# A change to a kernel

A Trainium2 kernel in raw Bass. Each change is traced through the code before it is run; then its result is given, and at the end why.

## The inputs

From the reference program:

~~~python
kernel_name = 'mk_gnn_preln_d4_gnn_r8_0139c0'
~~~

The reference program's inputs, by name, type and shape:

~~~text
x: float32 [12500, 64]
src: int32 [212500]
dst: int32 [212500]
edge_attr_16: float32 [212500, 16]
edge_attr_64: float32 [212500, 64]
L0_gnn_We_w: float32 [64, 64]
L0_gnn_We_b: float32 [64]
L0_gnn_eps: float32 [1, 1]
L0_gnn_W1: float32 [64, 128]
L0_gnn_b1: float32 [128]
L0_gnn_W2: float32 [128, 64]
L0_gnn_b2: float32 [64]
L1_gnn_W_m1: float32 [144, 64]
L1_gnn_b_m1: float32 [64]
L1_gnn_W_m2: float32 [64, 64]
L1_gnn_b_m2: float32 [64]
L1_gnn_W_u1: float32 [128, 64]
L1_gnn_b_u1: float32 [64]
L1_gnn_W_u2: float32 [64, 64]
L1_gnn_b_u2: float32 [64]
L1_gnn_gamma: float32 [64]
L1_gnn_beta: float32 [64]
L2_gnn_theta_w: float32 [64, 64]
L2_gnn_theta_b: float32 [64]
L2_gnn_phi_w: float32 [64, 64]
L2_gnn_phi_b: float32 [64]
L3_gnn_ws0: float32 [64, 128]
L3_gnn_wn0: float32 [64, 128]
L3_gnn_b0: float32 [128]
L3_gnn_ws1: float32 [128, 128]
L3_gnn_wn1: float32 [128, 128]
L3_gnn_b1: float32 [128]
L3_gnn_ws2: float32 [128, 64]
L3_gnn_wn2: float32 [128, 64]
L3_gnn_b2: float32 [64]
~~~

## The kernel

This version passes the check below. Parts that the changes do not touch are left out, as marked.

~~~python
import numpy as np
import concourse.bass as bass
from concourse import mybir
from contextlib import ExitStack
N = 12500
E = 212500
D = 64
H = 128
P = 128
LN_EPS = 1e-5
U = 16
HALF = U // 2
NT = -(-E // (P * U)) * U
# ... lines 14 to 23 left out
CHUNKS = -(-N // P)
ROWS = CHUNKS * P
COLS = ROWS + P
C7 = 7
NLOOP = CHUNKS // C7
NC = C7 * P
NF = C7 * D
assert C7 * NLOOP == CHUNKS
def tiles_before(k, ahead=0):
    return min(-(-(NC * (k + 1) + E - N) // P) - ahead, -(-E // P) - ahead)
# ... lines 34 to 46 left out
PACK = dict(ident=(128, 128), iota=(128, 128), wet=(64, 128), w1=(64, 128), b1=(128, 1), w2=(128, 64), b2=(128, 64),
# ... lines 48 to 50 left out
            sb1=(128, 128), wn1=(128, 128), wns2=(128, 128), sb2=(128, 64), zero=(128, 1), index=(128, 1))
AT = {}
# ... lines 53 to 56 left out
def gnn(nc, x_in, src_in, dst_in, next_in, dstrow_in, prevrow_in, ea_in, ef_in, pack_in, out):
    ctx = ExitStack()
    with ctx:
# ... lines 60 to 64 left out
        table = [nc.dram_tensor(f"table{k}", (ROWS, w), F32).ap() for k, w in enumerate(widths)]
        table_nm = [t.rearrange("(p c) f -> p (c f)", p=P) for t in table]
# ... lines 67 to 73 left out
        agg = sb("agg", [P, COLS])
        big = sb("big", [P, COLS])
        x_nm = sb("x_nm", [P, CHUNKS * D])
        h_nm = sb("h_nm", [P, CHUNKS * D])
# ... lines 78 to 85 left out
        W = sb("W", [P, WCOLS])
# ... lines 87 to 94 left out
        def w(name):
            r, c = PACK[name]
            return W[0:r, AT[name]:AT[name] + c]
# ... lines 98 to 104 left out
        def bank(b, n=512, o=0, rows=P):
            return PS[0:rows, b * 512 + o:b * 512 + o + n]
        def n3(ap):
            return ap.rearrange("p (c f) -> p c f", c=C7)
        msg_f, rest, S_f = arena[:, 0:U * H], arena[:, U * D:AR - U * P], arena[:, AR - U * P:AR]
        S = S_f.rearrange("p (t w) -> p t w", t=U)
# ... lines 111 to 124 left out
        class Pass:
            def __init__(self, k, name, rows):
# ... lines 127 to 134 left out
                self.added = sem(f"{name}_added")
        PL0, PL1, PL2, PL3a, PL3b, PL3c = (Pass(k, n, r) for k, (n, r) in enumerate(
# ... lines 137 to 140 left out
        for ps, n in ((PL3a, "l3a"), (PL3b, "l3b"), (PL3c, "l3c")):
# ... lines 142 to 145 left out
        PL2.used = sem("l2_used")
# ... lines 147 to 150 left out
        def late_slots(ps, who, stages, eng, body, tiles, more, behind=0):
            for stage in stages:
                stage.start(eng, who)
            at = ps.late
            for k in range(NLOOP + more):
                if k < NLOOP:
                    to = slot_at(k, ps.end)
                    if behind:
                        to = to + behind if to < ps.end else NT
                    tiles(at, to)
                    at = to
                body(k)
        def all_stored(eng, stage):
            for h in range(2):
                eng.wait_ge(late_stored[stage][h], NLOOP // 2 * (32 if stage is BT else 16))
        def turn_of(k, late):
            return k - late if 0 <= k - late < NLOOP else None
# ... lines 168 to 187 left out
        def row_turn(eng, ps, who, q, h, between=None):
# ... lines 189 to 224 left out
        def pool_gathers(pool, ps, used, unit, count=NIT):
# ... lines 226 to 258 left out
        def dve_s(dve, ps, i, column, js, numbers=None):
# ... lines 260 to 264 left out
        def dve_add(dve, ps, b, i, js, first=0):
            for j in js:
                dve.wait_ge(ps.summed, i * U + j + 1 + U)
                dve.wait_ge(ps.added, i * U + j + 4)
                win = agg[0:ps.rows, bass.ds(b[first + j], P)]
                dve.tensor_tensor(out=win, in0=acc_slot(j, ps.rows), in1=win, op=ALU.add).then_inc(ps.added, 1)
# ... lines 271 to 303 left out
        win = big[:, 0:U * D].rearrange("p (t f) -> p t f", t=U)
        rel_all = big[:, U * D:U * D + HALF * P].bitcast(BF16).rearrange("p (h e) -> p h e", h=2)
        gap = big[:, 2 * U * P:2 * U * P + 4 * P]
        ST = big[:, 3 * U * P:3 * U * P + HALF * P].rearrange("p (t e) -> p t e", t=HALF)
        neg_col = w("index")
        relrow_f = h_nm[:, 2 * NT + NT // 2:3 * NT].bitcast(BF16)
        mask_f = h_nm[:, 2 * NT:2 * NT + NT // 2].bitcast(BF16)
# ... lines 311 to 315 left out
        class Stage:
            def __init__(self, name, on=None, turns=NLOOP, **steps):
                self.steps = {who: names.split() for who, names in steps.items()}
                on = on or {}
                self.sem = {who: on[who].sem[who] if who in on else sem(f"{name}_{who}") for who in steps}
                self.base = {who: on[who].end[who] if who in on else 0 for who in steps}
                self.end = {who: self.base[who] + (turns + 1) * len(names) for who, names in self.steps.items()}
                self.told = {who: 0 for who in steps}
            def start(self, eng, who):
                if who in self.sem:
                    eng.sem_inc(self.sem[who], len(self.steps[who]))
            def done(self, ins, who, name):
                names = self.steps[who]
                assert names[self.told[who] % len(names)] == name, (who, name)
                self.told[who] += 1
                ins.then_inc(self.sem[who], 1)
            def after(self, eng, i, *whos):
                for what in whos:
                    who, name = what.rstrip("<").split(".")
                    k = len(self.steps[who])
                    ahead = 0 if what.endswith("<") else k
                    eng.wait_ge(self.sem[who], i * k + self.base[who] + ahead + self.steps[who].index(name) + 1)
        def skewed(eng, who, stages, body, count=NLOOP):
# ... lines 339 to 348 left out
        NORM = "{0}sum {0}centred {0}sumsq {0}var {0}rstd {0}normed"
        AX0 = Stage("ax0", turns=NLOOP // 2, dve=NORM.format("") + " tab", act="squared std")
        AX1 = Stage("ax1", turns=NLOOP // 2, dve=NORM.format("") + " tab", act="squared std", sp="stored")
        AY = Stage("ay", turns=NLOOP // 2, pe="HT0 HT1", act="hT0 hT1")
        B0 = Stage("b0", pe="Z", act="zT zero", on=dict(pe=AY, act=AX0))
        B1 = Stage("b1", pe="O", dve="x", on=dict(dve=AX0))
        BY = Stage("by", dve="sum centred")
        BV = Stage("bv", act="squared std", dve="sumsq var rstd normed", on=dict(act=AX1, dve=AX1))
        BT = Stage("bt", pe="HT TAB", act="hT hT2 tab_even tab", on=dict(act=AY))
        C0 = Stage("c0", pe="H1T RU", act="hc hc2 agT h1T h1T2 rT rT2", pool="zero hb", on=dict(pe=B0, act=B0))
        C1 = Stage("c1", pe="O", act="vsquared vstd", dve="v0 v " + NORM.format("v"), pool="scaled shifted x",
                   on=dict(pe=B1, act=BV, dve=B1))
        CY = Stage("cy", act="squared std", dve="sum centred sumsq var rstd normed2 normed", on=dict(act=BT, dve=BV))
        CT = Stage("ct", pe="HT THPH", act="hT hT2", on=dict(pe=BT))
        CU = Stage("cu", act="tab", dve="diff", sp="stored")
        D0 = Stage("d0", act="aggc zero", on=dict(act=C0))
        D1 = Stage("d1", pe="T", dve="y keep kept", on=dict(pe=C0, dve=C1))
        DY = Stage("dy", dve="sum centred", on=dict(dve=CY))
        DV = Stage("dv", act="squared std", dve="sumsq var rstd normed", on=dict(act=C1))
# ... lines 368 to 378 stand in the diff
        tb2_f = arena[:, AR - NC:AR]
        tb2 = tb2_f.rearrange("p (h c f) -> p h c f", h=2, c=C7)
        hc, xc, sq, hs, tb, vv = (n3(a) for a in (hc_f, xc_f, sq_f, hs_f, tb_f, v_f))
        a_xc, a_sq, a_hs, a_tb = (a.rearrange("p (h c f) -> p h c f", h=2, c=C7) for a in carve(*[2 * NF] * 4))
        a_tb_f = arena[:, 6 * NF:8 * NF]
        aggc, kept = uT, zT[:, 0:NF]
        at_b = [U * P * 3 + HALF * P, NC, NF, NF, 4 * P, NC, NC]
        b_zT, b_xc_f, b_sq_f, b_hT, *b_tab = (big[:, sum(at_b[:k]):sum(at_b[:k + 1])] for k in range(1, len(at_b)))
        b_xc, b_sq = n3(b_xc_f), n3(b_sq_f)
        d_hT, d_keep_f = arena[:, U * D + sum(at_d):U * D + sum(at_d) + NC], arena[:, U * D + sum(at_d) + NC:U * D + sum(at_d) + NC + NF]
        d_xc_f, d_aggc = W[:, AT["wet"]:AT["wet"] + NF], big[0:D, (NLOOP - 1) * NC:NLOOP * NC]
        d_xc, d_keep = n3(d_xc_f), n3(d_keep_f)
        z_f, zs_f, zT3, *zr_f = (h_nm[:, k * NC:(k + 1) * NC] for k in range(5))
        late_tb_f = [h_nm[:, 5 * NC + k * NF:5 * NC + (k + 1) * NF] for k in range(2)]
        late_v_f = h_nm[:, 0:NF]
        zr = [n3(a) for a in zr_f]
        def nf(i):
            return bass.ds(i * NF, NF)
        def ncol(i):
            return bass.ds(i * NC, NC)
        NA = C7 // 2 * P + P
        NB = NC - NA
        OA = NA // P * D
        (c_hc, c_uT, c_r, c_xc_f, c_sq_f, c_hs_f, c_hT, c_tb_f, c_v_f, c_vn_f, c_h1, c_xv_f, c_sv_f, c_hb_f, c_deg
         ) = carve(NF, NC, NA, NF, NF, NF, NA, NF, NF, NF, NA, NF, NF, NF, P)
        c_xc, c_sq, c_hs, c_tb, c_v, c_vn, c_xv, c_sv, c_hb = (
            n3(a) for a in (c_xc_f, c_sq_f, c_hs_f, c_tb_f, c_v_f, c_vn_f, c_xv_f, c_sv_f, c_hb_f))
# ... lines 406 to 409 left out
        def halves():
            return [(0, 512), (512, NC)]
        def chunk(c, n=P):
            return slice(c * n, (c + 1) * n)
        s_tab = {lp: sem(f"rows_stored{n}") for n, lp in enumerate((AX1, CU))}
        d_stored = sem("d_stored")
        late_stored = {lp: [sem(f"late_stored{n}_{h}") for h in range(2)] for n, lp in enumerate((BT, E2, F4))}
        block = ctx.enter_context(nc.Block())
        @block.sync
        def _(sp):
# ... lines 420 to 423 left out
            for k, a in enumerate((dst_in, next_in, dstrow_in, prevrow_in, dst_in[0:1, :].to_broadcast([P, NT]))):
                sp.dma_start(big[:, k * NT:(k + 1) * NT].bitcast(I32), a).then_inc(s_load, 16)
            barrier(sp, "sp")
            def store_loop(lp, what, src, dst, n, count=NLOOP):
# ... lines 428 to 434 left out
            store_loop(AX1, "dve.tab", a_tb_f, table_nm[0], 2 * NF, NLOOP // 2)
# ... lines 436 to 459 left out
            sp.dma_start(dst_dram[ROWS:ROWS + P, :], agg[:, ROWS:ROWS + D]).then_inc(s_mask, 16)
# ... lines 461 to 482 left out
            def windows_in(i, h):
# ... lines 484 to 486 left out
                sp.dma_start(rel_all[:, h, :], rel_dram[0:1, bass.ds((i * 2 + h) * HALF * P, HALF * P)]
                             .to_broadcast([P, HALF * P])).then_inc(rel_in_sem[h], 16)
# ... lines 489 to 506 left out
            sp.dma_start(deg_dram[0:1, :], agg[D:D + 1, 0:ROWS]).then_inc(s_load, 16)
            sp.wait_ge(s_load, 8 * 16)
            sp.dma_start(c_deg[0:CHUNKS, :], deg_dram[0, :].rearrange("(c p) -> c p", p=P)).then_inc(s_load, 16)
# ... lines 510 to 512 left out
            def mask_in(i, h):
                sp.wait_ge(scanned, i * 4 + h * 2 + 2)
                sp.dma_start(mask[:, h, :], mask_dram[0:1, bass.ds((i * 2 + h) * HALF * P, HALF * P)]
                             .to_broadcast([D, HALF * P])).then_inc(mask_in_sem[h], 16)
# ... lines 517 to 522 left out
            for i in range(LATE0 // U, NIT):
                for h in range(2):
                    mask_in(i, h)
                if i == LATE0 // U:
                    sp.wait_ge(PL2.used, LATE0 + U)
# ... lines 528 to 544 left out
            def store(stage, what, n, src, dst, width):
                stage.after(sp, n, what)
                sp.dma_start(dst[:, n * width:(n + 1) * width], src).then_inc(late_stored[stage][n % 2], 16)
# ... lines 548 to 560 left out
            for n in range(NLOOP):
                GX.after(sp, n, "dve.x")
                sp.dma_start(out[:, n * NF:(n + 1) * NF], x_nm[:, n * NF:(n + 1) * NF]).then_inc(out_stored, 16)
            sp.wait_ge(out_stored, 16 * NLOOP)
            barrier(sp, "sp")
        @block.gpsimd
        def _(pool):
# ... lines 568 to 572 left out
            pool.memset(agg[D:P, :], 0.0).then_inc(s_zero, 1)
            pool.memset(agg[0:D, ROWS:COLS], 0.0).then_inc(s_zero, 1)
# ... lines 575 to 592 left out
                    C0.done(pool.tensor_copy(agg[0:D, ncol(k)], w("zero")[0:D].to_broadcast([D, NC])), "pool", "zero")
# ... lines 594 to 608 left out
            pool.wait_ge(d_stored, 16 * NLOOP)
# ... lines 610 to 618 left out
        def _(act):
            def copy(lp, i, name, dst, src, *waits, func=ACT.Copy, **kw):
                lp.after(act, i, *waits)
                lp.done(act.activation(dst, src, func, **kw), "act", name)
# ... lines 623 to 646 left out
            def split_copy(lp, i, name, dst, b, *waits, **kw):
                copy(lp, i, name, dst[:, 0:NB], bank(b, NB), *waits, **kw)
# ... lines 649 to 654 left out
            def slot_b(k):
# ... lines 656 to 664 left out
                if (n := turn_of(k, 4)) is not None:
                    if n > 1:
                        act.wait_ge(late_stored[BT][n % 2], 32 * (n // 2))
                    tab = b_tab[n % 2]
# ... lines 669 to 673 left out
                    act.dma_start(table_nm[1][:, n * NF:(n + 1) * NF], tab[:, 0:NF]).then_inc(late_stored[BT][n % 2], 16)
# ... lines 675 to 685 left out
            def spread_tiles(i, g):
# ... lines 687 to 693 left out
                act.activation(ST[:, g % 2 * 4:g % 2 * 4 + 4, :], gap.rearrange("p (t e) -> p t e", t=4), ACT.Relu,
                               bias=1.0, scale=-1.0).then_inc(spread, 1)
# ... lines 696 to 717 left out
            def loop_c(k, x, v, y, t, u):
                n, m, r = k - 1, k - 2, k - 3
                if x:
                    hk = n3(h_nm[:, nf(k)])
                    copy(C0, k, "hc", n3(c_hc)[:, 0::2, :], hk[:, 0:NA // P, :], "pe.H1T<")
                    copy(C0, k, "hc2", n3(c_hc)[:, 1::2, :], hk[:, NA // P:C7, :])
                    copy(C0, k, "agT", c_uT[0:D + 1], agg[0:D + 1, ncol(k)], "pe.RU<")
                if u:
                    CT.after(act, k - 4, "pe.THPH")
                    copy(CU, k - 4, "tab", c_tb, n3(bank(0, NC))[:, :, 0:D], "sp.stored<", "dve.diff<")
                if t:
                    split_copy(CT, r, "hT", c_hT, 3, "pe.HT", "pe.THPH<")
                if x:
                    split_copy(C0, k, "h1T", c_h1, 2, "pe.H1T", "pe.RU<")
                if v:
                    copy(C1, n, "vsquared", c_sv_f, c_xv_f, "dve.vcentred", func=ACT.Square)
                if y:
                    copy(CY, m, "squared", c_sq_f, c_xc_f, "dve.centred", func=ACT.Square)
                if x:
                    if v:
                        C1.after(act, n, "pe.O")
                    split_copy(C0, k, "rT", c_r, 4, "pe.RU", func=ACT.Relu, bias=w("bu1"))
                if v:
                    copy(C1, n, "vstd", stat1[:, 3], stat1[:, 2], "dve.vvar", func=ACT.Sqrt)
                if y:
                    copy(CY, m, "std", stat[:, 3], stat[:, 2], "dve.var", func=ACT.Sqrt)
            skewed(act, "act", (C0, C1, CY, CT, CU), loop_c)
            def back_copy(n, h, b):
                act.wait_ge(back_t, n + 3)
                act.wait_ge(PL2.summed, n * 4 + 12)
                act.activation(back[:, h, :], bank(b, 4 * D), ACT.Copy).then_inc(back_sb, 1)
            act.sem_inc(back_sb, 2)
            with act.Fori(0, LATE0 // U) as i:
                for g in range(4):
                    back_copy(i * 4 + g, g % 2, 4 + g % 2)
            def late_backs(frm, to):
                for n in range(frm // 4, to // 4):
                    if n > LATE0 // 4:
# ... lines 756 to 778 stand in the diff
            act.wait_ge(d_stored, 16 * NLOOP)
            barrier(act, "act")
            def row_pass(ps):
                row_numbers_in(act, "act", 0, 0)
                row_numbers_in(act, "act", 1, 1)
                with act.Fori(0, QUADS) as q:
                    for h in range(2):
                        row_turn(act, ps, "act", q, h)
                row_numbers_done(act, ps, "act")
            def no_tiles(frm, to):
                pass
            row_pass(PL3a)
            def cleared(stage, n):
                copy(stage, n, "zero", agg[:, n * NC:(n + 1) * NC], w("zero").to_broadcast([P, NC]), "pe.M")
            def features_e(n):
                E1.after(act, n, "dve.sum")
                if n > 1:
                    E2.after(act, n - 1, "pe.ZT<")
                    act.wait_ge(late_stored[E2][n % 2], 16 * (n // 2))
                copy(E2, n, "z", zr_f[n % 2], zs_f, func=ACT.Relu)
# ... lines 799 to 804 stand in the diff
                if k < NLOOP and (n := turn_of(k, 1)) is not None:
# ... lines 806 to 812 stand in the diff
                F1.after(act, n, "dve.sum")
                if n > 1:
                    F2.after(act, n - 1, "pe.ZT<")
                copy(F2, n, "z", zr_f[n % 2], zs_f, func=ACT.Relu)
            def slot_f(k):
                if k >= NLOOP and (n := turn_of(k, 1)) is not None:
# ... lines 819 to 826 stand in the diff
                    copy(F3, n, "zT", zT3, bank(2, NC), "pe.BOTH<")
                if k < NLOOP and (n := turn_of(k, 1)) is not None:
                    features_f(n)
                if (n := turn_of(k, 1)) is not None:
                    cleared(F1, n)
            late_slots(PL3b, "act", (F1, F2, F3, F4), act, slot_f, no_tiles, 4)
            barrier(act, "act")
            row_pass(PL3c)
            barrier(act, "act")
        @block.vector
        def _(dve):
            count = [0]
            def setup(ins):
                count[0] += 1
                ins.then_inc(s_setup, 1)
                dve.wait_ge(s_setup, count[0])
            def chain(lp, i, name, ins):
                lp.done(ins, "dve", name)
                lp.after(dve, i, "dve." + name)
            def norm_centre(lp, i, src, pre="", xc=xc, stat=stat):
                chain(lp, i, pre + "sum", dve.reduce_sum(stat[:, 0], src, AX.X))
                chain(lp, i, pre + "centred", dve.scalar_tensor_tensor(
                    out=xc, in0=stat[:, 0].to_broadcast([P, C7, D]), scalar=-1.0 / D, in1=src, op0=ALU.mult,
                    op1=ALU.add))
            def norm_var(lp, i, pre="", sq=sq, stat=stat):
                lp.after(dve, i, f"act.{pre}squared")
                chain(lp, i, pre + "sumsq", dve.reduce_sum(stat[:, 1], sq, AX.X))
                chain(lp, i, pre + "var", dve.tensor_scalar(stat[:, 2], stat[:, 1], 1.0 / D, LN_EPS, ALU.mult, ALU.add))
            def norm_scale(lp, i, dst, pre="", relu=True, xc=xc, stat=stat):
                rstd = stat[:, 1]
                lp.after(dve, i, f"act.{pre}std")
                chain(lp, i, pre + "rstd", dve.reciprocal(rstd, stat[:, 3]))
                if relu:
                    ins = dve.scalar_tensor_tensor(out=dst, in0=xc, scalar=0.0, in1=rstd.to_broadcast([P, C7, D]),
                                                   op0=ALU.max, op1=ALU.mult)
                else:
                    ins = dve.tensor_tensor(dst, xc, rstd.to_broadcast([P, C7, D]), ALU.mult)
                chain(lp, i, pre + "normed", ins)
            def bcast(name, n=D):
                return w(name).rearrange("p (c f) -> p c f", c=1).to_broadcast([P, C7, n])
            dve.wait_ge(s_load_x, 2 * 16)
            setup(dve.tensor_scalar(one_eps[:, :], w("eps"), 1.0, None, ALU.add))
# ... lines 869 to 871 left out
            with dve.Fori(0, NLOOP // 2) as k:
                two = [(h, lp, st, n3(x_nm[:, nf(k * 2 + h)])) for h, lp, st in ((0, AX0, stat), (1, AX1, stat1))]
# ... lines 874 to 880 left out
                for h, lp, _, _ in two:
                    AX1.after(dve, k, "sp.stored<")
                    chain(lp, k, "tab", dve.tensor_tensor(a_tb[:, h], a_hs[:, h], bcast("we_b"), ALU.add))
            dve.wait_ge(s_load, 7 * 16)
            dst, nxt, dstrow, prevrow, base_b = (big[:, k * NT:(k + 1) * NT].bitcast(I32) for k in range(5))
            f0, f1 = big[:, 5 * NT:6 * NT], big[:, 6 * NT:7 * NT]
            rel_f, m_f = h_nm[:, 0:NT], h_nm[:, NT:2 * NT]
            hi_i, lo_i = f0.bitcast(I32), f1.bitcast(I32)
            setup(dve.tensor_scalar(hi_i, src_idx[:, 0:NT], 7, None, ALU.logical_shift_right))
            setup(dve.tensor_scalar(lo_i, src_idx[:, 0:NT], P - 1, None, ALU.bitwise_and))
            setup(dve.scalar_tensor_tensor(out=src_idx[:, 0:NT], in0=lo_i, scalar=float(CHUNKS), in1=hi_i,
                                           op0=ALU.mult, op1=ALU.add))
            setup(dve.tensor_tensor(rel_f, dst, base_b, ALU.subtract))
            setup(dve.tensor_copy(rel[:, 0:NT], rel_f))
            barrier(dve, "dve")
            def late_adds(ps):
                def tiles(frm, to):
                    for t in range(frm, to):
                        if t == frm or t % U == 0:
                            n = min(U - t % U, to - t)
                            b, t0 = dve_bases(slice(ps.first + t, ps.first + t + n)), t
                        dve.wait_ge(ps.summed, min(t // 4 * 4 + 4, ps.end) + U)
                        dve.wait_ge(ps.added, t + 4)
                        win = agg[0:ps.rows, bass.ds(b[t - t0], P)]
                        dve.tensor_tensor(out=win, in0=late_slot(t, ps.rows), in1=win, op=ALU.add).then_inc(ps.added, 1)
                        if t + HALF < ps.end:
                            dve_s(dve, ps, t // U, rel, [t % U + HALF], w("iota"))
                return tiles
            def sum_pass(ps):
                dve.sem_inc(ps.added, 4)
                setup(dve.tensor_copy(iota_ps, w("iota")))
                dve_s(dve, ps, 0, rel, range(HALF))
                with dve.Fori(0, ps.late // U) as i:
                    b = dve_bases(bass.ds(i * U, U))
# ... lines 915 to 920 stand in the diff
                    for j in js:
                        if j == 0 and after_row:
                            after_row()
                        dve_add(dve, ps, b, i, [j])
                        dve_s(dve, ps, i, rel, [j + HALF])
                def row_s(q, h):
                    dve.wait_ge(rows_summed[h], q + ps.turns + 1)
                    dve.tensor_scalar(out=row_S[:, h, :], in0=iota_ps,
                                      scalar1=rel[:, bass.ds(q * 2 + ROW_AT + h, 1)],
                                      scalar2=None, op0=ALU.is_equal).then_inc(rows_ready[h], 1)
                def row_add(q, h, done):
                    b = dve_bases(bass.ds(q * 2 + ROW_AT + h, 1))
                    dve.wait_ge(rows_summed[h], q + ps.turns + 2)
                    dve.wait_ge(ps.added, done + 4)
                    win = agg[0:ps.rows, bass.ds(b[0], P)]
                    dve.tensor_tensor(out=win, in0=bank(4 + h, P, 0, ps.rows), in1=win, op=ALU.add
# ... lines 937 to 942 left out
                    if not first:
                        row_add(q - 1, 1, q * 4 * U + U)
                    regular(q * 4 + 1, range(U), None if first else row_is_in(q - 1, 1))
                    regular(q * 4 + 2, range(U))
                    row_add(q, 0, q * 4 * U + 3 * U)
                    regular(q * 4 + 3, range(U), row_is_in(q, 0))
                dve.sem_inc(ps.added, 4)
                if ps is PL3a:
                    dve.sem_inc(rows_added[0], 1)
                    dve.sem_inc(rows_added[1], 1)
                setup(dve.tensor_copy(iota_ps, w("iota")))
# ... lines 954 to 960 stand in the diff
            dve.memset(ef_f[:, :], 1.0).then_inc(s_ones, 1)
            setup(dve.tensor_tensor(m_f, dst, nxt, ALU.not_equal))
            setup(dve.scalar_tensor_tensor(out=rel_f, in0=rel_f, scalar=1.0, in1=m_f, op0=ALU.add, op1=ALU.mult))
            setup(dve.tensor_scalar(rel_end[:, 0:NT], rel_f, -1.0, None, ALU.add))
            setup(dve.tensor_tensor(m_f, dstrow, prevrow, ALU.is_equal))
            setup(dve.tensor_scalar(m_f, m_f, -0.5, 3.3895313892515355e38, ALU.add, ALU.mult))
            setup(dve.tensor_scalar(mask_f, m_f, 2.0, None, ALU.mult))
            by_row = dstrow.rearrange("q (c e) -> q c e", e=P)
            dve.tensor_tensor(relrow_f.rearrange("q (c e) -> q c e", e=P), by_row,
                              by_row[:, :, 0:1].to_broadcast([P, NT // P, P]), ALU.subtract).then_inc(s_mask, 1)
            dve.wait_ge(s_comb, 1)
            dve.tensor_copy(wz[:, :], bank(7, P)).then_inc(s_comb, 1)
            sum_pass(PL0)
            all_x = x_nm.rearrange("p (c f) -> p c f", c=CHUNKS)
            setup(dve.tensor_tensor(all_x, all_x, w("b2").rearrange("p (c f) -> p c f", c=1).to_broadcast([P, CHUNKS, D]),
                                    ALU.add))
            dve.wait_ge(s_mask, 65)
            def slot_b(k):
                rstd = stat[:, 1]
                if (n := turn_of(k, 2)) is not None:
                    BV.after(dve, n, "act.squared")
                    chain(BV, n, "sumsq", dve.reduce_sum(stat[:, 1], b_sq, AX.X))
                    chain(BV, n, "var", dve.tensor_scalar(stat[:, 2], stat[:, 1], 1.0 / D, LN_EPS, ALU.mult, ALU.add))
                if (n := turn_of(k, 1)) is not None:
                    xn = x_nm[:, nf(n)]
                    B1.after(dve, n, "pe.O")
                    chain(B1, n, "x", dve.tensor_tensor(xn, bank(4, NF), xn, ALU.add))
                    chain(BY, n, "sum", dve.reduce_sum(stat[:, 0], n3(xn), AX.X))
                if (n := turn_of(k, 2)) is not None:
                    BV.after(dve, n, "act.std")
                    chain(BV, n, "rstd", dve.reciprocal(rstd, stat[:, 3]))
                    chain(BV, n, "normed", dve.scalar_tensor_tensor(
                        out=n3(h_nm[:, nf(n)]), in0=b_xc, scalar=0.0, in1=rstd.to_broadcast([P, C7, D]),
                        op0=ALU.max, op1=ALU.mult))
                if (n := turn_of(k, 1)) is not None:
                    chain(BY, n, "centred", dve.scalar_tensor_tensor(
                        out=b_xc, in0=stat[:, 0].to_broadcast([P, C7, D]), scalar=-1.0 / D, in1=n3(x_nm[:, nf(n)]),
                        op0=ALU.mult, op1=ALU.add))
            late_slots(PL0, "dve", (B1, BY, BV), dve, slot_b, late_adds(PL0), 2)
# ... lines 1000 to 1018 left out
            setup(dve.memset(msg1[:, :, D:D + 1], 1.0))
            setup(dve.tensor_copy(iota_ps, w("iota")))
            dve.sem_inc(PL1.added, 4)
            def edge_sums(i, g):
# ... lines 1023 to 1026 left out
                dve.tensor_tensor(pre[:, g % 2, :], bank(4 + g % 2, 4 * D),
                                  ewl[:, g // 2, (g % 2) * 4 * D:(g % 2 + 1) * 4 * D], ALU.add).then_inc(pre_ew, 1)
# ... lines 1029 to 1031 left out
                dve.tensor_tensor(pre[:, g % 2, :], pre[:, g % 2, :],
                                  msg_f[:, 4 * g * D:4 * (g + 1) * D], ALU.add).then_inc(PL1.used, 1)
# ... lines 1034 to 1080 left out
            setup(dve.tensor_tensor(w("thb"), w("thb"), w("phb"), ALU.add))
            setup(dve.tensor_scalar(rdeg[:, :, 0], deg[:, :], 1.0, None, ALU.max))
            setup(dve.reciprocal(rdeg[:, :, 0], rdeg[:, :, 0]))
            setup(dve.tensor_scalar(no_in[:, :, 0], deg[:, :], 0.0, None, ALU.is_equal))
            setup(dve.memset(run[:, 1, :], 0.0))
            setup(dve.memset(d_hT[D:D + 1], 1.0))
            setup(dve.tensor_tensor(h_nm[:, :], h_nm[:, :], x_nm[:, :], ALU.add))
            dve.sem_inc(PL2.added, 4)
            dve.sem_inc(scanned, 4)
            def scan(n, g, b):
                dve.wait_ge(PL2.used, n * 4 + 4 + U)
# ... lines 1092 to 1098 left out
            lagging_adds(PL2, rel_end, lambda i, g: scan(i * 4 + g, g, g % 2), LATE0 // U)
            def late_scans(frm, to):
                for n in range(frm // 4, to // 4 + (to == NT and frm < to)):
                    if n < NT // 4:
                        scan(n, n % 4, 0)
                        if n * 4 + HALF < NT:
                            dve_s(dve, PL2, n // 4, rel_end, range(n % 4 * 4 + HALF, n % 4 * 4 + HALF + 4))
                    if n == frm // 4 or n % 4 == 0:
                        b, first = dve_bases(slice(n * 4 - 4, min(n * 4 + 12, NT))), n
                    for j in range(4):
                        t = n * 4 - 4 + j
                        dve.wait_ge(PL2.summed, (t + 1 if n == LATE0 // 4 else n * 4) + U)
                        dve.wait_ge(PL2.added, t + 4)
                        win = agg[0:D, bass.ds(b[(n - first) * 4 + j], P)]
                        acc = acc_slot(t, D) if n == LATE0 // 4 else late_slot(t, D)
                        dve.tensor_tensor(out=win, in0=acc, in1=win, op=ALU.add).then_inc(PL2.added, 1)
            def slot_d(k):
                rstd = stat[:, 1]
                if (n := turn_of(k, 2)) is not None:
                    DV.after(dve, n, "act.squared")
                    chain(DV, n, "sumsq", dve.reduce_sum(stat[:, 1], n3(h_nm[:, nf(n)]), AX.X))
                    chain(DV, n, "var", dve.tensor_scalar(stat[:, 2], stat[:, 1], 1.0 / D, LN_EPS, ALU.mult, ALU.add))
                if (n := turn_of(k, 1)) is not None:
                    v = h_nm[:, nf(n)]
                    D1.after(dve, n, "pe.T")
                    chain(D1, n, "y", dve.tensor_tensor(v, bank(4, NF), v, ALU.add))
                    chain(D1, n, "keep", dve.scalar_tensor_tensor(
                        out=d_keep, in0=n3(v), scalar=0.0, in1=no_in[:, n * C7:(n + 1) * C7, :].to_broadcast([P, C7, D]),
                        op0=ALU.mult, op1=ALU.is_equal))
                    hold(dve)
                    chain(D1, n, "kept", dve.copy_predicated(x_nm[:, nf(n)], d_keep_f.bitcast(I32), v))
                    chain(DY, n, "sum", dve.reduce_sum(stat[:, 0], n3(x_nm[:, nf(n)]), AX.X))
                if (n := turn_of(k, 2)) is not None:
                    DV.after(dve, n, "act.std")
                    chain(DV, n, "rstd", dve.reciprocal(rstd, stat[:, 3]))
                    chain(DV, n, "normed", dve.scalar_tensor_tensor(
                        out=n3(h_nm[:, nf(n)]), in0=d_xc, scalar=0.0, in1=rstd.to_broadcast([P, C7, D]),
                        op0=ALU.max, op1=ALU.mult))
                if (n := turn_of(k, 1)) is not None:
                    chain(DY, n, "centred", dve.scalar_tensor_tensor(
                        out=d_xc, in0=stat[:, 0].to_broadcast([P, C7, D]), scalar=-1.0 / D, in1=n3(x_nm[:, nf(n)]),
                        op0=ALU.mult, op1=ALU.add))
            late_slots(PL2, "dve", (D1, DY, DV), dve, slot_d, late_scans, 2, 4)
            barrier(dve, "dve")
            def mean_and_self(first, nextone, k):
                first.after(dve, k, "pe.M")
                chain(first, k, "mean", dve.tensor_tensor(
                    z_f.rearrange("p (c f) -> p c f", c=C7), bank(0, NC).rearrange("p (c f) -> p c f", c=C7),
                    rdeg[:, k * C7:(k + 1) * C7, :].to_broadcast([P, C7, H]), ALU.mult))
# ... lines 1148 to 1164 stand in the diff
                if (n := turn_of(k, 0)) is not None:
                    late_v = n3(late_v_f)
                    GX.after(dve, n, "pe.T")
                    chain(GX, n, "mean", dve.tensor_tensor(
                        late_v, n3(bank(0, NF)), rdeg[:, n * C7:(n + 1) * C7, :].to_broadcast([P, C7, D]), ALU.mult))
                    chain(GX, n, "sum", dve.tensor_tensor(late_v_f, late_v_f, big[:, nf(n)], ALU.add))
# ... lines 1171 to 1180 stand in the diff
            barrier(dve, "dve")
        @block.tensor
        def _(pe):
            def mm(out_, lhsT, rhs, start=True, stop=True):
                return pe.matmul(out_, lhsT, rhs, start=start, stop=stop)
            def transposes(dst_bank, src3, rows_in, cols_in):
                hold(pe)
                for c in range(C7):
                    last = pe.transpose(bank(dst_bank, rows_in, c * rows_in, cols_in), src3(c),
                                        w("ident")[0:rows_in, 0:rows_in])
                return last
            barrier(pe, "pe")
            AY.start(pe, "pe")
            with pe.Fori(0, NLOOP // 2) as i:
                for h, lp in enumerate((AX0, AX1)):
                    lp.after(pe, i, "dve.normed")
# ... lines 1197 to 1199 left out
            def sum_tiles(ps, i, js, message, waits=None):
                for j in js:
# ... lines 1202 to 1204 left out
                    pe.wait_ge(ps.added, i * U + j + 1)
# ... lines 1206 to 1218 left out
            with pe.Fori(0, LATE0 // U) as i:
                for h in range(2):
                    edge_terms(i * 2 + h, h, 4 + h, i + 1)
                    for j in range(h * HALF, (h + 1) * HALF):
                        pe.wait_ge(PL0.s_ready, i * U + j + 1)
                        pe.wait_ge(PL0.added, i * U + j + 1)
# ... lines 1225 to 1227 left out
            def late_tiles0(frm, to):
                for t in range(frm, to):
# ... lines 1230 to 1232 left out
                    if t % 4 == 0:
                        pe.wait_ge(PL0.added, t + 4 if t == LATE0 else t)
# ... lines 1235 to 1244 left out
            def slot_b(k):
# ... lines 1246 to 1257 left out
                if (n := turn_of(k, 0)) is not None:
                    pe.wait_ge(PL0.added, tiles_before(n) + 4)
# ... lines 1260 to 1352 left out
            pe.transpose(bank(7, CHUNKS), c_deg[0:CHUNKS, :], w("ident")[0:CHUNKS, 0:CHUNKS]).then_inc(s_comb, 1)
            barrier(pe, "pe")
            pe.sem_inc(PL2.used, U)
            pe.sem_inc(PL2.summed, U)
            pe.sem_inc(back_t, 2)
            def forth(i, g, b, ahead):
                pe.wait_ge(scanned, i * 4 + g + ahead)
                for j in range(4 * g, 4 * g + 4):
                    tile_landed(pe, PL2, i, j)
                    hold(pe)
                    pe.transpose(bank(b, P, j % 4 * P, D), PL2.msg[:, j, :], w("ident")).then_inc(PL2.used, 1)
# ... lines 1364 to 1384 left out
            def late_back_and_sums(n):
                back_transposes(n // 4, n % 4, 1)
                for t in range(n * 4, n * 4 + 4):
                    pe.wait_ge(PL2.s_ready, t + 1)
                    if t % 4 == 0:
                        pe.wait_ge(PL2.added, t + 4 if t == LATE0 else t)
                    mm(late_slot(t, D), back[:, n % 2, t % 4 * D:(t % 4 + 1) * D], S[:, t % U, :]).then_inc(PL2.summed, 1)
            def late_groups(frm, to):
# ... lines 1393 to 1398 left out
                if to == NT and frm < to:
                    late_back_and_sums(NT // 4 - 1)
                    pe.wait_ge(PL2.summed, NT + U)
                    pe.sem_inc(PL3a.summed, U)
            def slot_d(k):
# ... lines 1404 to 1413 left out
                if (n := turn_of(k, 4)) is not None:
                    DT.after(pe, n, "act.hT", "act.self<")
                    for c in range(C7):
                        last = mm(bank(2, H, c * H), d_hT[0:D + 1, chunk(c)], w("ws0"))
                    DT.done(last, "pe", "SELF")
                if (n := turn_of(k, 3)) is not None:
                    DV.after(pe, n, "dve.normed")
                    DT.after(pe, n, "act.hT<")
                    if (m := turn_of(k, 1)) is not None:
                        D1.after(pe, m, "dve.y")
                    DT.done(transposes(4, lambda c: n3(h_nm[:, n * NF:(n + 1) * NF])[:, c, :], P, D), "pe", "HT")
            late_slots(PL2, "pe", (D1, DT), pe, slot_d, late_groups, 4, 4)
            barrier(pe, "pe")
            def sage_pass(ps):
                def regular(i, js):
                    sum_tiles(ps, i, js, lambda j: ps.msg[:, j, :], waits=lambda j: tile_landed(pe, ps, i, j))
                def row_sum(q, h):
# ... lines 1431 to 1433 left out
                    mm(bank(4 + h, P, 0, ps.rows), row_msg[:, h, 0:ps.width], row_S[:, h, :]
# ... lines 1435 to 1443 left out
                if ps is PL3a:
# ... lines 1445 to 1450 left out
            def late_sums(ps, then=None):
                def tiles(frm, to):
                    for t in range(frm, to):
                        tile_landed(pe, ps, t // U, t % U)
                        pe.wait_ge(ps.s_ready, t + 1)
                        if t % 4 == 0:
                            pe.wait_ge(ps.added, t + 4 if t == LATE else t)
# ... lines 1458 to 1462 left out
            def all_added(ps, n):
                pe.wait_ge(ps.added, tiles_before(n, ROW_TILES) + 4)
                if n == 0:
                    for h in range(2):
                        pe.wait_ge(rows_added[h], ps.turns + QUADS + 1)
                        pe.wait_ge(rows_ready[h], ps.turns_s + QUADS + 1)
                    pe.wait_ge(ps.s_ready, LATE + HALF)
                hold(pe)
            def product(dst_bank, lhsT, weight):
                for c in range(C7):
                    last = mm(bank(dst_bank, H, c * H), lhsT[:, chunk(c)], w(weight))
                return last
            def slot_e(k):
                if (n := turn_of(k, 0)) is not None:
                    all_added(PL3a, n)
# ... lines 1478 to 1484 stand in the diff
                    E3.after(pe, n, "act.zT<")
                    E2.done(transposes(2, lambda c: zr[n % 2][:, c, :], P, H), "pe", "ZT")
            def slot_f(k):
                if (n := turn_of(k, 0)) is not None:
                    all_added(PL3b, n)
                    F1.after(pe, n, "dve.mean<")
# ... lines 1491 to 1497 stand in the diff
                    F3.after(pe, n, "act.zT<")
                    F2.done(transposes(2, lambda c: zr[n % 2][:, c, :], P, H), "pe", "ZT")
            def slot_g(k):
                if (n := turn_of(k, 0)) is not None:
                    all_added(PL3c, n)
                    GX.after(pe, n, "dve.mean<")
                    hold(pe)
                    for c in range(C7):
                        last = pe.transpose(bank(0, D, c * D), agg[0:D, n * NC + c * P:n * NC + (c + 1) * P],
                                            w("ident")[0:D, 0:D])
                    GX.done(last, "pe", "T")
            sage_pass(PL3a)
            late_slots(PL3a, "pe", (E1, E2, E3), pe, slot_e, late_sums(PL3a, PL3b), 3)
            barrier(pe, "pe")
            sage_pass(PL3b)
            late_slots(PL3b, "pe", (F1, F2, F3), pe, slot_f, late_sums(PL3b, PL3c), 3)
            barrier(pe, "pe")
            sage_pass(PL3c)
            late_slots(PL3c, "pe", (GX,), pe, slot_g, late_sums(PL3c), 0)
            barrier(pe, "pe")
def kernel(x, src, dst, edge_attr_16, edge_attr_64, L0_gnn_We_w, L0_gnn_We_b, L0_gnn_eps, L0_gnn_W1, L0_gnn_b1,
# ... lines 1519 to 1526 left out
    def tiles(v):
        return np.ascontiguousarray(v.reshape(NT, P).T)
# ... lines 1529 to 1534 left out
    x_p = np.pad(a(x), ((0, ROWS - N), (0, 0))).reshape(CHUNKS, P, D).transpose(1, 0, 2).reshape(P, CHUNKS * D)
    ea_p = np.pad(a(edge_attr_64), ((0, pad), (0, 0))).reshape(NT // HALF, HALF, P, D).transpose(0, 2, 1, 3)
    ef_p = np.pad(a(edge_attr_16), ((0, pad), (0, 0))).T
# ... lines 1538 to 1542 left out
    parts = dict(
        ident=eye, iota=np.broadcast_to(np.arange(P, dtype=np.float32), (P, P)),
        wet=np.concatenate([eye[0:D, 0:D], a(L0_gnn_We_w).T], axis=1), w1=a(L0_gnn_W1), b1=col(L0_gnn_b1), w2=a(L0_gnn_W2),
# ... lines 1546 to 1548 left out
        wm2t=np.concatenate([a(L1_gnn_W_m2).T, col(L1_gnn_b_m2)], axis=1),
# ... lines 1550 to 1552 left out
        thph=np.concatenate([np.concatenate([a(L2_gnn_theta_w).T, a(L2_gnn_phi_w).T], axis=1)] * 2),
        thb=col(L2_gnn_theta_b), phb=col(L2_gnn_phi_b),
        ws0=np.concatenate([a(L3_gnn_ws0), row(L3_gnn_b0)]), wn0=a(L3_gnn_wn0), ws1=a(L3_gnn_ws1),
        sb1=every(L3_gnn_b1, H), wn1=a(L3_gnn_wn1), wns2=np.concatenate([a(L3_gnn_wn2), a(L3_gnn_ws2)], axis=1),
        sb2=every(L3_gnn_b2, D), zero=np.zeros((P, 1), np.float32),
# ... lines 1558 to 1573 left out
~~~

## The check

Each version is built for the chip and then run in the instruction-level simulator with its race detector on. The run must end, and the outputs must be finite and agree with the reference within bounds. A version can fail by a data race, a semaphore race, a deadlock, NaN or inf, wrong values, a read of memory that it has not written, or a refusal by the build. The simulator fills memory that was never written with NaN and refuses most reads of bytes that still belong to an earlier tile. The race detector takes semaphore waits and drains, with what follows from them, as order. Queue order serves between TensorE's matmuls and transposes, except in the row-tile case below; on another engine it does not order a compute instruction's write after an earlier compute instruction's read, whatever the distance. It also counts as data races, when nothing orders them, two engines on one PSUM bank and 32-partition quadrant, reads included; two matmuls from different row tiles of one tiling mode into one bank and quadrant; and two Pool instructions in which different Q7 cores both read or both write the same 16 partitions, the cores being counted from each operand's start partition. A wait on an engine's compute instruction covers its earlier compute instructions. Most reads of SBUF or PSUM bytes last written under another tensor's name are refused, padding included.

## Change 1, to the kernel above

~~~diff
--- before.py
+++ after.py
@@ -368,11 +368,12 @@
         DT = Stage("dt", pe="HT SELF", act="hT self", on=dict(pe=C1, act=CY))
         E1 = Stage("e1", pe="M", dve="mean sum", act="zero", on=dict(pe=D1, dve=D1, act=D0))
         E2 = Stage("e2", pe="ZT", act="z", on=dict(pe=DT, act=DV))
-        E3 = Stage("e3", pe="SELF", act="zT", dve="self", on=dict(pe=CT, act=CT, dve=CU))
+        E3 = Stage("e3", pe="SELF", act="zT", on=dict(pe=CT, act=CT))
+        E4 = Stage("e4", act="self")
         F1 = Stage("f1", pe="M", dve="mean sum", act="zero", on=dict(pe=E1, dve=E1, act=E1))
         F2 = Stage("f2", pe="ZT", act="z", on=dict(pe=E2, act=E2))
         F3 = Stage("f3", pe="BOTH", act="zT", on=dict(pe=E3, act=E3))
-        F4 = Stage("f4", act="tab", dve="self", on=dict(dve=E3))
+        F4 = Stage("f4", act="self tab")
         GX = Stage("gx", pe="T", dve="mean sum x")
         (hc_f, uT, zT, xc_f, sq_f, hs_f, hT, tb_f, v_f, r1) = carve(
             NF, NC, NC, NF, NF, NF, NC, NF, NF, NC)
@@ -756,23 +757,31 @@
                         back_copy(n - 1, (n - 1) % 2, 1)
                 if to == NT and frm < to:
                     back_copy(NT // 4 - 1, 1, 1)
+            def table_out(n):
+                DV.after(act, n, "dve.normed")
+                act.dma_start(table_nm[3][:, n * NF:(n + 1) * NF], h_nm[:, n * NF:(n + 1) * NF]).then_inc(d_stored, 16)
+            def sums_out(n):
+                act.wait_ge(PL2.added, tiles_before(n) + 4)
+                if n:
+                    D1.after(act, n - 1, "pe.T")
+                copy(D0, n, "aggc", d_aggc, agg[0:D, n * NC:(n + 1) * NC], func=ACT.Identity, bias=w("thb"))
+                D0.after(act, n, "act.aggc")
+                copy(D0, n, "zero", agg[0:D, n * NC:(n + 1) * NC], w("zero")[0:D].to_broadcast([D, NC]))
             def slot_d(k):
-                if (n := turn_of(k, 3)) is not None:
-                    DV.after(act, n, "dve.normed")
-                    act.dma_start(table_nm[3][:, n * NF:(n + 1) * NF], h_nm[:, n * NF:(n + 1) * NF]).then_inc(d_stored, 16)
+                if (n := turn_of(k, 3)) is not None and k < NLOOP:
+                    table_out(n)
+                if k == NLOOP - 1:
+                    sums_out(k)
                 if (n := turn_of(k, 2)) is not None:
                     DY.after(act, n, "dve.centred")
                     copy(DV, n, "squared", h_nm[:, n * NF:(n + 1) * NF], d_xc_f, func=ACT.Square)
                     copy(DV, n, "std", stat[:, 3], stat[:, 2], "dve.var", func=ACT.Sqrt)
+                if k >= NLOOP - 1 and (n := turn_of(k, 2)) is not None:
+                    table_out(n)
                 if (n := turn_of(k, 4)) is not None:
                     copy(DT, n, "self", big[:, n * NC:(n + 1) * NC], bank(2, NC), "pe.SELF")
-                if (n := turn_of(k, 0)) is not None:
-                    act.wait_ge(PL2.added, tiles_before(n) + 4)
-                    if n:
-                        D1.after(act, n - 1, "pe.T")
-                    copy(D0, n, "aggc", d_aggc, agg[0:D, n * NC:(n + 1) * NC], func=ACT.Identity, bias=w("thb"))
-                    D0.after(act, n, "act.aggc")
-                    copy(D0, n, "zero", agg[0:D, n * NC:(n + 1) * NC], w("zero")[0:D].to_broadcast([D, NC]))
+                if k < NLOOP - 1:
+                    sums_out(k)
                 if (n := turn_of(k, 3)) is not None:
                     copy(DT, n, "hT", d_hT[0:D], bank(4, NC, rows=D), "pe.HT", "pe.SELF<")
             late_slots(PL2, "act", (D0, DV, DT), act, slot_d, late_backs, 4, 4)
@@ -799,6 +808,9 @@
             def slot_e(k):
                 if k >= NLOOP and (n := turn_of(k, 1)) is not None:
                     features_e(n)
+                if (n := turn_of(k, 4)) is not None:
+                    E3.after(act, n, "pe.SELF")
+                    copy(E4, n, "self", big[:, n * NC:(n + 1) * NC], bank(4, NC))
                 if (n := turn_of(k, 3)) is not None:
                     E2.after(act, n, "pe.ZT")
                     copy(E3, n, "zT", zT3, bank(2, NC), "pe.SELF<")
@@ -806,7 +818,7 @@
                     features_e(n)
                 if (n := turn_of(k, 1)) is not None:
                     cleared(E1, n)
-            late_slots(PL3a, "act", (E1, E2, E3), act, slot_e, no_tiles, 3)
+            late_slots(PL3a, "act", (E1, E2, E3, E4), act, slot_e, no_tiles, 4)
             barrier(act, "act")
             row_pass(PL3b)
             def features_f(n):
@@ -819,8 +831,10 @@
                     features_f(n)
                 if (n := turn_of(k, 4)) is not None:
                     F3.after(act, n, "pe.BOTH")
+                    F1.after(act, n, "dve.sum")
                     if n > 1:
                         act.wait_ge(late_stored[F4][n % 2], 16 * (n // 2))
+                    copy(F4, n, "self", n3(big[:, n * NF:(n + 1) * NF]), n3(bank(4, NC))[:, :, D:2 * D])
                     copy(F4, n, "tab", n3(late_tb_f[n % 2]), n3(bank(4, NC))[:, :, 0:D])
                 if (n := turn_of(k, 3)) is not None:
                     F2.after(act, n, "pe.ZT")
@@ -915,6 +929,13 @@
                     for j in range(U):
                         dve_add(dve, ps, b, i, [j])
                         dve_s(dve, ps, i, rel, [j + HALF])
+            def own_bias(ps, part):
+                if ps is not PL3a:
+                    name, width = ("sb1", H) if ps is PL3b else ("sb2", D)
+                    n = CHUNKS // 2
+                    own = big[:, part * n * width:(part + 1) * n * width].rearrange("p (c f) -> p c f", c=n)
+                    setup(dve.tensor_tensor(own, own, w(name).rearrange("p (c f) -> p c f", c=1).to_broadcast([P, n, width]),
+                                            ALU.add))
             def row_sums_pass(ps):
                 def regular(i, js, after_row=None):
                     b = dve_bases(bass.ds(i * U + ps.first, len(js)))
@@ -954,7 +975,9 @@
                 dve_s(dve, ps, 0, rel, range(HALF))
                 row_s(0, 0)
                 row_s(0, 1)
+                own_bias(ps, 0)
                 quad(0, True)
+                own_bias(ps, 1)
                 with dve.Fori(1, QUADS) as q:
                     quad(q, False)
                 row_add(QUADS - 1, 1, LATE)
@@ -1148,17 +1171,9 @@
                 nextone.after(dve, k, "act.z<")
                 chain(first, k, "sum", dve.tensor_tensor(zs_f, z_f, big[:, ncol(k)], ALU.add))
             def slot_e(k):
-                if (n := turn_of(k, 4)) is not None:
-                    E3.after(dve, n, "pe.SELF")
-                    chain(E3, n, "self", dve.tensor_tensor(
-                        n3(big[:, ncol(n)]), n3(bank(4, NC)), bcast("sb1", H), ALU.add))
                 if (n := turn_of(k, 0)) is not None:
                     mean_and_self(E1, E2, n)
             def slot_f(k):
-                if (n := turn_of(k, 4)) is not None:
-                    F4.after(dve, n, "act.tab")
-                    chain(F4, n, "self", dve.tensor_tensor(
-                        n3(big[:, nf(n)]), n3(bank(4, NC))[:, :, D:2 * D], bcast("sb2"), ALU.add))
                 if (n := turn_of(k, 0)) is not None:
                     mean_and_self(F1, F2, n)
             def slot_g(k):
@@ -1171,10 +1186,10 @@
                     chain(GX, n, "x", dve.scalar_tensor_tensor(out=x_nm[:, nf(n)], in0=late_v_f, scalar=0.0,
                                                                in1=x_nm[:, nf(n)], op0=ALU.max, op1=ALU.add))
             row_sums_pass(PL3a)
-            late_slots(PL3a, "dve", (E1, E3), dve, slot_e, late_adds(PL3a), 4)
+            late_slots(PL3a, "dve", (E1,), dve, slot_e, late_adds(PL3a), 0)
             barrier(dve, "dve")
             row_sums_pass(PL3b)
-            late_slots(PL3b, "dve", (F1, F4), dve, slot_f, late_adds(PL3b), 4)
+            late_slots(PL3b, "dve", (F1,), dve, slot_f, late_adds(PL3b), 0)
             barrier(dve, "dve")
             row_sums_pass(PL3c)
             late_slots(PL3c, "dve", (GX,), dve, slot_g, late_adds(PL3c), 0)
@@ -1478,7 +1493,8 @@
                     E1.after(pe, n, "dve.mean<")
                     E1.done(product(0, agg[0:D, n * NC:(n + 1) * NC], "wn0"), "pe", "M")
                 if (n := turn_of(k, 3)) is not None:
-                    E3.after(pe, n, "act.zT", "dve.self<")
+                    E3.after(pe, n, "act.zT")
+                    E4.after(pe, n, "act.self<")
                     E3.done(product(4, zT3, "ws1"), "pe", "SELF")
                 if (n := turn_of(k, 2)) is not None:
                     E2.after(pe, n, "act.z")
@@ -1491,7 +1507,7 @@
                     F1.done(product(0, agg[:, n * NC:(n + 1) * NC], "wn1"), "pe", "M")
                 if (n := turn_of(k, 3)) is not None:
                     F3.after(pe, n, "act.zT")
-                    F4.after(pe, n, "act.tab<", "dve.self<")
+                    F4.after(pe, n, "act.tab<")
                     F3.done(product(4, zT3, "wns2"), "pe", "BOTH")
                 if (n := turn_of(k, 2)) is not None:
                     F2.after(pe, n, "act.z")
~~~

### Trace

**Step 1, hunks.**
1. Stages: E3 loses its `dve` step; new E4 (act `self`, fresh semaphore, base 0); F4 becomes act `self tab`, no `dve`.
2. ACT `slot_d`: the table store and the sums become `table_out` and `sums_out`; from k = 13 both come earlier. Touches `h_nm`, `d_stored`, `d_aggc` (in `big`), `agg`.
3. ACT `slot_e`: E4 copies bank(4, NC) (banks 4 and 5) to `big`; 4 extra turns.
4. ACT `slot_f`: F4 `self` copies columns D:2D of each chunk to `big`.
5. DVE `own_bias`: adds sb1/sb2 to `big` in two halves; two calls around `quad(0, True)`.
6. DVE `slot_e`, `slot_f`: the self adds go; stage lists shrink, extra turns 0.
7. PE: the waits on `dve.self<` become E4 `act.self<`, or are dropped for F4.

**Step 2, constants.** CHUNKS = 98, NLOOP = 14, NC = 896, NF = 448, NT = 104·16 = 1664, COLS = 12672.

**Step 3, E4 counts.** E4 has one step, so `start` gives 1 and `end` is not reused. PE before SELF(n) waits `act.self<`: n·1 + 0 + 0 + 0 + 1 = n + 1. For n = 0 that is 1, met by start; n = 1 needs 2, which is self(0); n = 13 needs 14, which is self(12). ACT starts it through `(E1, E2, E3, E4)`. Should PE see an unstarted count, it simply waits. E3's act and pe chains keep their bases from CT. Does any later stage use E3's or F4's `dve`? F3 uses only E3's pe and act, and GX has no `on`. No orphan remains.

**Step 4, F4 counts.** Two act steps, start 2. PE before BOTH(n) waits `act.tab<`: 2n + 0 + 1 + 1 = 2n + 2; n = 1 gives 4 = start plus self(0), tab(0). So both reads of banks 4 and 5 are finished before PE rewrites them. `done` asserts the order self, tab; the code calls self and then tab. A completed `act.tab` is 2n + 4 = 2 + 2(n + 1); the formula in `after` computes this from the step list, so a store waiting on that name remains right. The store call itself is left out.

**Step 5, E pipeline, deadlock?** ACT slot k: self(k−4) needs SELF(k−4), issued in PE slot k−1; zT(k−3) needs ZT(k−3) from PE slot k−1 and SELF(k−4). PE slot k: SELF(k−3) needs zT(k−3) and self(k−4), both in ACT slot k and dependent only on PE slot k−1.
First trip k = 4: self(0) after SELF(0) of PE slot 3. Last: SELF(13) in PE slot 16, self(13) in ACT slot 17; range is 14 + 4 = 18 slots, so it is reached.
At k = 14 ACT first runs `features_e(13)`, which needs E1 sum(13) from DVE slot 13, and that needs z(12) from ACT slot 13. No cycle.

**Step 6, `big` overwritten too early?** E4 self(n) writes columns 896n to 896n+895, which the DVE sum(n) reads. `features_e(n)` waits `E1.after(act, n, "dve.sum")` on ACT before z(n), far ahead of self(n). In F, self(n) writes 448n to 448n+447, inside the old chunk n//2 ≤ n, read by sum(n//2). The added `F1.after(act, n, "dve.sum")` covers it. For n = 13: columns 5824 to 6271 belong to chunk 6, summed long since. The old ACT write by DT self is ordered through the same sum only if the sum itself followed it; that rests on z increments from ACT and the barrier. These orders close.

**Step 7, operands.** E4 reads PSUM fp32 on ACT and writes SBUF, which the Trainium skill's PSUM page permits. F4 self is [P, 7, 64] from a strided PSUM view into contiguous SBUF, equal shapes. `own_bias` has SBUF operands starting at partition 0, so the different-quadrant hazard on the VectorE page does not arise.

**Step 8, `own_bias` coverage.** n = 49. For PL3b width 128: [0, 6272) and [6272, 12544), all 98 chunks, within 12672. For PL3c width 64: [0, 3136) and [3136, 6272) = 14·448. The layouts are chunk·width, the same as ncol and nf. It is skipped for PL3a, where `big` holds DT self whose ws0 product already includes the bias row (`ws0` concatenates b0, `d_hT[D:D+1]` is 1.0). So each bias is added once: sb1 to E's values before F's sum, sb2 to F's values before GX's sum. The `setup` wait orders each add before subsequent DVE reads, and both calls lie outside a Fori, so absolute counts hold.
Are sb1 and sb2 still intact in W? The removed code read the same names at the later part of the preceding phase. Nothing printed writes W after d_xc, which starts at wet and spans 448 columns. PACK's middle names are left out, but the old code consumed the same bytes after D.

**Step 9, who orders ACT's last self against `own_bias` and PE's row sums?** self(13) is ACT's last instruction of the E phase and no stage wait names it. `barrier(act, "act")` follows, and DVE and PE pass their own barriers before `own_bias` and `sage_pass`. The body of `barrier` is left out. It must order ACT's work for other engines elsewhere: `cleared` zeroing of `agg` before the next pass and DT self into `big` lie before such barriers. The printed lines show no way for it to miss self(13). The row sums into banks 4 and 5 lie behind the same barrier.

**Step 10, `slot_d` coverage.** `table_out` with turn 3 and k < 14: k = 3..13 gives n = 0..10. Then turn 2 with k ≥ 13: k = 13, 14, 15 gives 11, 12, 13. At k = 13 both fire, for 10 and 11; none is doubled or lost. `d_stored` reaches 16·14, the value awaited. `sums_out` runs k = 0..12 late in the slot, k = 13 early, and for k > 13 neither condition holds.

**Step 11, `slot_d`, deadlock in the tail?** ACT slot 13, `sums_out(13)`: tiles_before(13) = min(ceil(212544/128), 1661) = 1661, so `PL2.added` ≥ 1665. DVE's tiles for slot 13 run to NT before its body, PE's and ACT's tiles likewise, so the wait precedes no body it needs. `D1.after(12, pe.T)` needs T(12) from PE slot 13, fed by aggc(12) of ACT slot 12.
Then squared(11) and std(11). `table_out(11)` waits normed(11): DVE slot 13 needs squared(11), T(12), std(11), all available. Next self(9), hT(10).
Slot 14: `table_out(12)` waits normed(12), behind y(13), behind T(13), which needs aggc(13), now issued earlier. T's further waits are left out, but ACT slots through 13 are complete by then.
Slot 15: normed(13) needs squared(13) and std(13) only. No cycle appears.

**Step 12, memory in the moved blocks.** d_aggc sits at columns 11648 on in `big`; DT self(13) writes there at k = 17, after SELF(13), behind HT(13), which is behind PE's T(13) in PE order. `table_out` reads h_nm after normed; the E phase rewrites h_nm only after `act.wait_ge(d_stored, 16 * NLOOP)` and the barrier. Closed.

**Step 13, weighing.** No fault was found. The riskiest new access is `own_bias` reading `big` chunk 13 just written by ACT; `barrier(act, "act")` against `barrier(dve, "dve")` closes it, with its body unseen. One more semaphore is allocated, and the total is not visible. The forecast is a pass.

Verdict before the run: it passes the check (chance of passing: 85 in 100).

### Result

The version failed with a data race.

~~~text
RaceCondition: Single-core race (core 0)
READ(agg) without proper synchronization with prior op WRITE(agg) which is DVE instruction #11786, but this READ is only synchronized with DVE instructions through #11784.
Prior Instruction I-15080 : DVE TensorTensor out=[dt.float32@agg_set:R[DVE_tmp_15083][[12672, 64], [1, 128]]] in=[dt.float32@PS_set+3840:[[4096, 64], [1, 128]], dt.float32@agg_set:R[DVE_tmp_15083][[12672, 64], [1, 128]]] op=AluOpType.add  update:S[l2_added]++1
Current Instruction I-7189 : ACT Activation wait:S[ay_pe]>=75 out=[dt.float32@big_set+11648:[[12672, 64], [1, 896]]] in=[dt.float32@agg_set+11648:[[12672, 64], [1, 896]], dt.float32@W_set+1476:[[2312, 64], [1, 1]], 1, 0] func=ActivationFunctionType.Identity  update:S[ax0_act]++1
~~~

## Trying a fix

The ACT Identity reads agg columns 11648 to 12543, which is aggc(13); its awaited DVE order ends at #11784, while #11786 adds into agg. `tiles_before(13)` = min(1661, 1661), so the wait for 1665 covers tiles 0 to 1660. `late_scans` still adds padding tiles 1661 to 1663, up to NT + 4 = 1668. Source PS+3840 is slot 2 of bank 7, likely tile 1662. Before the change, ACT slot 13 first ran std(11), whose `dve.var` wait stands behind all of DVE's tiles; calling `sums_out(k)` ahead of it lost that order. The repair must cover the last adds for both the read and the zeroing. Waiting for NT + 4 does so directly and keeps the early call. Chunks 0 to 12 keep their old place.

~~~diff
--- before.py
+++ after.py
@@ -762,5 +762,5 @@
                 act.dma_start(table_nm[3][:, n * NF:(n + 1) * NF], h_nm[:, n * NF:(n + 1) * NF]).then_inc(d_stored, 16)
             def sums_out(n):
-                act.wait_ge(PL2.added, tiles_before(n) + 4)
+                act.wait_ge(PL2.added, NT + 4 if n == NLOOP - 1 else tiles_before(n) + 4)
                 if n:
                     D1.after(act, n - 1, "pe.T")
~~~

Add t waits for `PL2.added` of t + 4, so 1668 is reached exactly after tile 1663. DVE runs those tiles before its body 13, and they need earlier bodies, the PE and ACT tiles of slot 13, Pool's gathers and SP's mask loads, none of which waits for ACT's body 13, so no cycle is expected. The same wait protects the zeroing. The main remaining risk is a second lost order in the E or F phase, where removed DVE waits may have covered a left-out access. Chance of passing: 86 in 100.

The patched version passed the check.

The pass confirms that waiting for 1668 orders both the read and the zeroing of the last `agg` chunk after the adds, and no second fault appeared; the patched version was not run on a chip. It cures the fault and keeps the early `sums_out(13)`, giving up only its overlap with the last three adds. The tie of PS+3840 to tile 1662 rests on the left-out `late_slot`, as its "likely" says.

## Why change 1 failed

By the check's rule, a wait on an engine's compute instruction covers its earlier compute instructions and nothing later, so a count short of the producer's last add does not by itself order that add. Before the change, the `dve.var` wait of std(11) supplied the missing order by this same rule, although the count was just as short.

The Trainium skill's overview says that engines run independently unless a semaphore orders them, so a chip has the same unordered pair. Whether values would suffer depends on the padding windows, which the printed lines do not settle.

The trace in hindsight. Step 11's finding of no deadlock holds, but it passed over the race. It wrote "`PL2.added` ≥ 1665" and "DVE's tiles for slot 13 run to NT", with NT = 1664 already in step 2, and tested the wait only for deadlock. It never set its count against the final total. Step 12, headed "memory in the moved blocks", checked `d_aggc` and `h_nm` but skipped `agg`, the buffer that `sums_out` reads and zeroes while DVE adds into it, so its "Closed." does not hold for the moved blocks.

The printed code showed the lost order, though not where the padding windows lie. In the last slot `late_scans` runs its groups through `to == NT` and signals each add with `then_inc(PL2.added, 1)`. Listing the waits in front of the moved block before and after the change would have exposed the lost one.

Step 13's claim of no fault, and its choice of `own_bias` as the riskiest access, fall with this. Steps 3, 4 and 8, on the stage counts and the `own_bias` ranges, hold.

To carry over. When a block moves ahead of other waits on its own engine, list the waits it used to follow. Then check that its own count, or a wait that still stands ahead of it, covers the producer's last earlier access to the same bytes, padding tiles included. Where the windows of those tiles are not known, as here, the final total (1668) is the count that surely covers them.
